# Rescheduling of the first sweep: W1 unit loads and splits, weight centring and the b0 load, and gate transposes interleaved into the tile sums

A Trainium2 kernel in raw Bass, reviewed for correctness before it was run.

## The reference

~~~python
import numpy as np
import jax
import jax.numpy as jnp
def _softmax(x, axis=-1):
    return jax.nn.softmax(x, axis=axis)
def _gelu(x):
    return jax.nn.gelu(x, approximate=True)
def _silu(x):
    return jax.nn.silu(x)
def _sigmoid(x):
    return jax.nn.sigmoid(x)
def _layernorm(x, axis=-1, eps=1e-05):
    m = jnp.mean(x, axis=axis, keepdims=True)
    v = jnp.var(x, axis=axis, keepdims=True)
    return (x - m) / jnp.sqrt(v + eps)
def _scatter_add(tgt, idx, src, axis=0):
    return tgt.at[idx].add(src)
def _segment_sum(src, seg, n):
    return jax.ops.segment_sum(src, seg, n)
kernel_name = 'mk_adj_ffn_d2_adj_r2_b4b8c9'
def setup_inputs(seed: int=0):
    np.random.seed(seed)
    _w = jnp.asarray
    def _rec_inputs():
        import jax
        import jax.numpy as jnp
        _gk = jax.random.key(seed)
        x = -0.0002928 + 1 * jax.random.normal(jax.random.fold_in(_gk, 1), (4096, 256), jnp.float32)
        _w = (1.0 + jnp.arange(4096, dtype=jnp.float32)) ** (-0.5)
        _w = _w / _w.mean()
        _pij = jnp.clip(0.00195312 * _w[:, None] * _w[None, :], 0.0, 1.0)
        _a = jax.random.uniform(jax.random.fold_in(_gk, 2), (4096, 4096)) < _pij
        _a = jnp.logical_or(_a, jnp.eye(4096, dtype=bool))
        _af = _a.astype(jnp.float32)
        adj = _af
        return (x, adj)
    x, adj = _rec_inputs()
    def _L0_gnn_setup():
        import jax, jax.numpy as jnp
        import numpy as np
        N = 4096
        F_IN = 256
        F_OUT = 256
        DENSITY = 0.01
        key = jax.random.key(seed)
        k_x, k_adj, k_w, k_b = jax.random.split(key, 4)
        input_features = jax.random.normal(k_x, (N, F_IN), dtype=jnp.float32)
        adj = (jax.random.uniform(k_adj, (N, N)) < DENSITY).astype(jnp.float32)
        idx = jnp.arange(N)
        adj = adj.at[idx, idx].set(1.0)
        W = jax.random.normal(k_w, (F_IN, F_OUT), dtype=jnp.float32) / np.sqrt(F_IN)
        b = jax.random.normal(k_b, (F_OUT,), dtype=jnp.float32) * 0.01
        return {'input_features': input_features, 'adj': adj, 'W': W, 'b': b}
    _L0_gnn_all = _L0_gnn_setup()
    _L0_gnn_in = {k: v for k, v in _L0_gnn_all.items() if k in ('W', 'b')}
    del _L0_gnn_all
    def _L0_ffn_setup():
        import jax, jax.numpy as jnp
        import numpy as np
        D_MODEL, D_FF, N_EXPERTS, TOP_K = (256, 1024, 8, 2)
        key = jax.random.key(seed)
        ks = jax.random.split(key, 7)
        B, S = (2, 1024)
        x = jax.random.normal(ks[0], (B, S, D_MODEL), dtype=jnp.float32)
        s1 = 1.0 / np.sqrt(D_MODEL)
        s2 = 1.0 / np.sqrt(D_FF)
        Wg = jax.random.normal(ks[1], (D_MODEL, N_EXPERTS), dtype=jnp.float32) * s1
        bg = jnp.zeros((N_EXPERTS,), dtype=jnp.float32)
        W1 = jax.random.normal(ks[2], (N_EXPERTS, D_MODEL, D_FF), dtype=jnp.float32) * s1
        b1 = jax.random.normal(ks[3], (N_EXPERTS, D_FF), dtype=jnp.float32) * s1
        W2 = jax.random.normal(ks[4], (N_EXPERTS, D_FF, D_MODEL), dtype=jnp.float32) * s2
        b2 = jax.random.normal(ks[5], (N_EXPERTS, D_MODEL), dtype=jnp.float32) * s2
        return {'x': x, 'Wg': Wg, 'bg': bg, 'W1': W1, 'b1': b1, 'W2': W2, 'b2': b2}
    _L0_ffn_all = _L0_ffn_setup()
    _L0_ffn_in = {k: v for k, v in _L0_ffn_all.items() if k in ('Wg', 'bg', 'W1', 'b1', 'W2', 'b2')}
    del _L0_ffn_all
    def _L1_gnn_setup():
        import jax, jax.numpy as jnp
        import numpy as np
        AVG_DEG = 32
        key = jax.random.key(seed)
        k1, k2, k3 = jax.random.split(key, 3)
        N, D_IN, D_OUT = (4096, 256, 256)
        x = jax.random.normal(k1, (N, D_IN), dtype=jnp.float32)
        u = jax.random.uniform(k2, (N, N), dtype=jnp.float32)
        A = (u < AVG_DEG / (2.0 * N)).astype(jnp.float32)
        A = A + A.T
        A = jnp.clip(A, 0.0, 1.0) * (1.0 - jnp.eye(N, dtype=jnp.float32))
        W = jax.random.normal(k3, (D_OUT, D_IN), dtype=jnp.float32) * (1.0 / np.sqrt(D_IN))
        b = jnp.zeros((D_OUT,), dtype=jnp.float32)
        return {'x': x, 'A': A, 'W': W, 'b': b}
    _L1_gnn_all = _L1_gnn_setup()
    _L1_gnn_in = {k: v for k, v in _L1_gnn_all.items() if k in ('W', 'b')}
    del _L1_gnn_all
    def _L1_ffn_setup():
        import jax, jax.numpy as jnp
        import numpy as np
        MARK_AX = 0
        OPCODE_BASE = 16
        OP_SHL = OPCODE_BASE + 23
        OP_SHR = OPCODE_BASE + 24
        ALU_LO = 64
        ALU_HI = 80
        AX_CARRY_LO = 96
        OUTPUT_LO = 128
        OUTPUT_HI = 144
        B, SEQ, D = (8, 16384, 256)
        key = jax.random.key(seed)
        ks = jax.random.split(key, 6)
        x = jax.random.uniform(ks[0], (B, SEQ, D), dtype=jnp.float32) * 0.4
        mark = (jax.random.uniform(ks[1], (B, SEQ)) < 0.75).astype(jnp.float32)
        op_sel = jax.random.randint(ks[2], (B, SEQ), 0, 3)
        lo = jax.random.randint(ks[3], (B, SEQ), 0, 16)
        hi = jax.random.randint(ks[4], (B, SEQ), 0, 16)
        sa = jax.random.randint(ks[5], (B, SEQ), 0, 16)
        oh = lambda idx: jax.nn.one_hot(idx, 16, dtype=jnp.float32)
        x = x.at[..., MARK_AX].set(mark)
        x = x.at[..., OP_SHL].set((op_sel == 1).astype(jnp.float32))
        x = x.at[..., OP_SHR].set((op_sel == 2).astype(jnp.float32))
        x = x.at[..., ALU_LO:ALU_LO + 16].set(oh(lo))
        x = x.at[..., ALU_HI:ALU_HI + 16].set(oh(hi))
        x = x.at[..., AX_CARRY_LO:AX_CARRY_LO + 16].set(oh(sa))
        return {'x_bd': x}
    _L1_ffn_all = _L1_ffn_setup()
    _L1_ffn_in = {k: v for k, v in _L1_ffn_all.items() if k in ()}
    del _L1_ffn_all
    return {'x': x, 'adj': adj, 'L0_gnn_W': _L0_gnn_in['W'], 'L0_gnn_b': _L0_gnn_in['b'], 'L0_ffn_Wg': _L0_ffn_in['Wg'], 'L0_ffn_bg': _L0_ffn_in['bg'], 'L0_ffn_W1': _L0_ffn_in['W1'], 'L0_ffn_b1': _L0_ffn_in['b1'], 'L0_ffn_W2': _L0_ffn_in['W2'], 'L0_ffn_b2': _L0_ffn_in['b2'], 'L1_gnn_W': _L1_gnn_in['W'], 'L1_gnn_b': _L1_gnn_in['b']}
def reference(x, adj, L0_gnn_W, L0_gnn_b, L0_ffn_Wg, L0_ffn_bg, L0_ffn_W1, L0_ffn_b1, L0_ffn_W2, L0_ffn_b2, L1_gnn_W, L1_gnn_b):
    import jax
    import jax.numpy as jnp
    def _L0_gnn_ref(input_features, adj, W, b):
        import jax, jax.numpy as jnp
        import numpy as np
        N = 4096
        F_IN = 256
        F_OUT = 256
        DENSITY = 0.01
        A = (adj != 0).astype(input_features.dtype)
        hidden = input_features @ W + b
        deg = jnp.sum(A, axis=0)
        return A @ hidden / deg[:, None]
    def _L0_ffn_ref(x, Wg, bg, W1, b1, W2, b2):
        import jax, jax.numpy as jnp
        import numpy as np
        D_MODEL, D_FF, N_EXPERTS, TOP_K = (256, 1024, 8, 2)
        B, S, D = x.shape
        xt = x.reshape(B * S, D)
        gate_logits = xt @ Wg + bg
        gate_scores = jax.nn.softmax(gate_logits, axis=-1)
        topk_scores, topk_idx = jax.lax.top_k(gate_scores, TOP_K)
        topk_scores = topk_scores / jnp.sum(topk_scores, axis=-1, keepdims=True)
        combine = jnp.sum(jax.nn.one_hot(topk_idx, N_EXPERTS, dtype=xt.dtype) * topk_scores[..., None], axis=1)
        h = jax.nn.gelu(jnp.einsum('td,edf->etf', xt, W1) + b1[:, None, :], approximate=False)
        expert_out = jnp.einsum('etf,efd->etd', h, W2) + b2[:, None, :]
        out = jnp.einsum('te,etd->td', combine, expert_out)
        return out.reshape(B, S, D)
    def _L1_gnn_ref(x, A, W, b):
        import jax, jax.numpy as jnp
        import numpy as np
        AVG_DEG = 32
        N = A.shape[0]
        A_t = A + jnp.eye(N, dtype=A.dtype)
        deg = jnp.sum(A_t, axis=1)
        d_inv_sqrt = jnp.where(deg > 0, jax.lax.rsqrt(deg), 0.0)
        adj_norm = A_t * d_inv_sqrt[:, None] * d_inv_sqrt[None, :]
        h = adj_norm @ x
        out = h @ W.T + b
        return jax.nn.relu(out)
    def _L1_ffn_ref(x_bd):
        import jax, jax.numpy as jnp
        import numpy as np
        MARK_AX = 0
        OPCODE_BASE = 16
        OP_SHL = OPCODE_BASE + 23
        OP_SHR = OPCODE_BASE + 24
        ALU_LO = 64
        ALU_HI = 80
        AX_CARRY_LO = 96
        OUTPUT_LO = 128
        OUTPUT_HI = 144
        B, SEQ, D = (8, 16384, 256)
        hot = x_bd > 0.5
        first16 = lambda off: jnp.argmax(hot[..., off:off + 16], axis=-1).astype(jnp.int32)
        lo = first16(ALU_LO)
        hi = first16(ALU_HI)
        sa = first16(AX_CARRY_LO)
        val = lo + 16 * hi
        shl = jnp.left_shift(val, sa) & 255
        shr = jnp.right_shift(val, sa)
        mark = hot[..., MARK_AX]
        is_shl = hot[..., OP_SHL]
        is_shr = jnp.logical_and(hot[..., OP_SHR], jnp.logical_not(is_shl))
        act_shl = jnp.logical_and(mark, is_shl)
        act_shr = jnp.logical_and(mark, is_shr)
        active = jnp.logical_or(act_shl, act_shr)
        res = jnp.where(act_shl, shl, jnp.where(act_shr, shr, 0))
        res = jnp.clip(res, 0, 255)
        rlo = res & 15
        rhi = res >> 4
        amp = 2.0 * active.astype(x_bd.dtype)
        add_lo = amp[..., None] * jax.nn.one_hot(rlo, 16, dtype=x_bd.dtype)
        add_hi = amp[..., None] * jax.nn.one_hot(rhi, 16, dtype=x_bd.dtype)
        out = x_bd.at[..., OUTPUT_LO:OUTPUT_LO + 16].add(add_lo)
        out = out.at[..., OUTPUT_HI:OUTPUT_HI + 16].add(add_hi)
        return out
    x = x + _L0_gnn_ref(_layernorm(x, axis=-1), adj, L0_gnn_W, L0_gnn_b)
    x = x + _L0_ffn_ref(_layernorm(x, axis=-1)[None], L0_ffn_Wg, L0_ffn_bg, L0_ffn_W1, L0_ffn_b1, L0_ffn_W2, L0_ffn_b2)[0]
    x = x + _L1_gnn_ref(_layernorm(x, axis=-1), adj, L1_gnn_W, L1_gnn_b)
    x = x + _L1_ffn_ref(_layernorm(x, axis=-1)[None])[0]
    return x
_drawn_inputs = setup_inputs
def setup_inputs(seed=0):
    import zlib
    import numpy as np
    out = dict(_drawn_inputs(seed))
    spreads = {'L0_ffn_bg': (0.0, 0.1), 'L1_gnn_b': (0.0, 0.1)}
    factors = {}
    for name, (base, spread) in spreads.items():
        noise = np.random.default_rng([zlib.crc32(name.encode()), seed]).standard_normal(out[name].shape)
        drawn = base * np.exp(spread * noise) if base else spread * noise
        out[name] = jnp.asarray(drawn.astype(out[name].dtype))
    for name, factor in factors.items():
        out[name] = (out[name] * factor).astype(out[name].dtype)
    return out
~~~

## The kernel before

This version passed the check below.

Parts that the change does not touch are left out, as marked.

~~~python
import concourse.bass as bass
from concourse import mybir
P = 128
T = 4096
NT = T // P
D = 256
DC = D // P
F = 1024
FC = F // P
E = 8
G = 8
NG = NT // G
SWEEP = 1024
NS = T // SWEEP
OT = SWEEP // P
RING = 8
NJG = NT // RING
RING2 = 16
EARLY = 4
HALF_SWEEP = 512
IB = SWEEP // HALF_SWEEP
SLOT = 256
SR = SLOT // P
OWN = E // SR
MAX_SLOTS = OWN + (2 * T + E * (SLOT - P - 1)) // SLOT
MAX_PAIRS = (MAX_SLOTS + 1) // 2
BLOCKS = 2 * MAX_PAIRS * SR
WS = 64.0
YS = 256.0
EPS = 1e-5
# ... lines 31 to 34 left out
ALU = mybir.AluOpType
ACT = mybir.ActivationFunctionType
AX = mybir.AxisListType.X
ds = bass.ds
UNITS = 2 * E * DC
W2_UNIT0 = E * DC
LATE_UNIT0 = 28
LATE_ROWS_UNIT = 24
MIDDLE_RING = 4
LAST_SLOT = 2 * MAX_PAIRS
ROW = D + E
HOTS = 4
XN_RING = 8
FLAG = 1.875
SUM_SCALE = 0.25
# ... lines 50 to 62 left out
def program(nc, x, adjT, W0, b0, Wg, bg, W1, b1t, W2, b2, WL, bL, identity, upper, out):
    ln_rows = nc.dram_tensor("ln_rows", [T + P, ROW], F32, kind="Internal").ap()
    x_rows = nc.dram_tensor("x_rows", [T + P, D], F32, kind="Internal").ap()
    end = nc.sbuf_usable_end - 32
    bottom = -(-nc.sbuf_base // 64) * 64
    X_AT = (end - NT * D * 4) // 64 * 64
    W_AT = X_AT + NT * D * 4 - UNITS * 2 * 1024 * 2
# ... lines 70 to 135 left out
    WORK_AT = keep.at
# ... lines 137 to 141 left out
    AFTER_AGG = work.at
    HALF_UNIT = 512
# ... lines 144 to 148 left out
    LATE_AT = W_AT - 16384
    adj_early = [Region(LATE_AT + k * 4096, W_AT)(f"adj_early{k}", [P, SWEEP], F32) for k in range(EARLY)]
    W2_u = W2.rearrange("e (h f p) d -> (e h) p f d", p=P, f=FC // 2)
    pb = [nc.alloc_psum_tensor(f"bank{i}", [P, 512], F32) for i in range(8)]
    sems = {}
    def sem(name):
        if name not in sems:
            sems[name] = nc.alloc_semaphore(name)
# ... lines 157 to 185 left out
    SUM_AT = w.at
# ... lines 187 to 189 left out
    SUMS_END = w.at
# ... lines 191 to 193 left out
    SHARED_AT = w.at
    unit_f = [w(f"unit_f{i}", [P, 1024], F32) for i in range(2)]
    w_f = w("w_f", [P, 2, DC, D], F32)
    w0_end = w("w0_end", [P, D], F32)
    wg_sb = w("wg_sb", [P, DC, E], F32)
# ... lines 199 to 242 left out
    weights = [(ident[:, :], identity),
               (w_f[:, 0, :, :], W0.rearrange("(c p) n -> p c n", p=P)),
               (w_f[:, 1, :, :], WL.rearrange("(c p) n -> p c n", p=P)),
               (w0_end[:, :], W0[D - 1:D, :].partition_broadcast(P)),
               (wg_sb[:, :, :], Wg.rearrange("(c p) n -> p c n", p=P)),
               (wg_end[:, :], Wg[D - 1:D, :].partition_broadcast(P))]
    consts = [(before[:, :], upper),
              (bL_all[:, :], bL.rearrange("(a n) -> a n", a=1).partition_broadcast(P)),
              (bg_all[:, :], bg.rearrange("(a n) -> a n", a=1).partition_broadcast(P)),
              (b1_sb[:, :], b1t)]
    x_v = x.rearrange("(n p) d -> p n d", p=P)
    adj_v = adjT.rearrange("(j p) i -> j p i", p=P)
    W1_unit = W1.rearrange("e (c p) f -> (e c) p f", p=P)
    mine = lambda s: pb[4 * (s % 2):4 * (s % 2) + 4]
    other = lambda s: pb[4 * ((s + 1) % 2):4 * ((s + 1) % 2) + 4]
    late = other(NS - 1) + mine(NS - 1)
    LAST = D - 1
    BIG = 3.0e38
    UNIT_AT = {}
    for s, at in ((0, range(5, 30, 8)), (1, range(4, 30, 5)), (2, range(4, 30, 5))):
        for j in at:
            UNIT_AT[s, j] = len(UNIT_AT)
    assert len(UNIT_AT) == W2_UNIT0 and NS == 4 and RING == G
    def unit_out(u, h):
        return w1_v[:, u, h, :, :]
    def unit_in(t):
        return unit_f[t][:, :].rearrange("p (h f) -> p h f", h=2)
    def middle_stage(u):
        return stage[(u - W2_UNIT0) % MIDDLE_RING]
    def place(n):
        return rows_early[:, n % 4, :] if n < NT // 2 else rows_late[:, n - NT // 2, :]
    def out_row(n, first_tile, tiles, table):
        return table[n * P:(n + tiles) * P, :].rearrange("(n p) d -> p n d", p=P)
    def over_tiles(ap):
        return ap.unsqueeze(1).broadcast_to([P, NT, E])
    def over_experts(ap):
        return ap.unsqueeze(2).broadcast_to([P, NT, E])
    AHEAD = 4
# ... lines 281 to 285 left out
    def gather(pool, indices, at):
        for r in range(SR):
            pool.indirect_dma_start(rows[:, r, :], None, ln_rows[:, :],
                                    bass.IndirectOffsetOnAxis(ap=indices[:, at + r:at + r + 1], axis=0)
                                    ).then_inc(sem("rows_loaded"), 16)
    XT_FROM, XT_EACH, ROWS_OUT_AT, ROWS_OUT_LAST = 20, 3, 4, 20
    PIECES = ((0, 2), (2, 6), (8, 8), (16, 8), (24, 8))
    with nc.Block(no_gpsimd_drain=True) as block:
        @block.sync
        def _(sp):
            def load_unit(u):
                sp.wait_ge(sem("unit_lo"), u + 1)
                sp.dma_start(unit_f[u % 2][:, :], W1_unit[u]).then_inc(sem(f"unit_loaded{u % 2}"), 16)
            for s in range(NS):
                for j in range(NT):
                    sp.wait_ge(sem("adj_used"), s * NT + j + 1)
                    sp.wait_ge(sem("deg_ready"), s * NT + j + 1)
                    sp.dma_start(adj_f[j % RING][:, :], adj_v[j, :, s * SWEEP:(s + 1) * SWEEP]).then_inc(sem(f"adj_full{j % RING}"), 16)
                    if (s, j) == (0, 3):
                        for dst, src in weights:
                            sp.dma_start(dst, src).then_inc(sem("weights_loaded"), 16)
                    if (s, j) in UNIT_AT:
                        load_unit(UNIT_AT[s, j])
                if s == 0:
                    for dst, src in consts:
                        sp.dma_start(dst, src).then_inc(sem("consts_loaded"), 16)
            def store_x1(g):
                sp.wait_ge(sem("x1_ready"), (g + 1) * G)
                sp.dma_start(x_rows[g * G * P:(g + 1) * G * P, :].rearrange("(n p) d -> p n d", p=P), agg[:, g * G:(g + 1) * G, :]
                             ).then_inc(sem("x1_stored"), 16)
            def store_rows(g):
                sp.wait_ge(sem("rows_lo_ready"), (g + 1) * G)
                k = g * G - NT // 2
                sp.dma_start(ln_rows[g * G * P:(g + 1) * G * P, 0:D].rearrange("(n p) d -> p n d", p=P), rows_late[:, k:k + G, :].bitcast(F32)
                             ).then_inc(sem("late_stored"), 16)
            def load_middle_unit(u):
                k = u - W2_UNIT0
                if k >= MIDDLE_RING:
                    sp.wait_ge(sem("middle_lo"), k - MIDDLE_RING + 1)
                sp.dma_start(middle_stage(u)[:, :].rearrange("p (f d) -> p f d", d=D), W2_u[k]
                             ).then_inc(sem(f"middle_loaded{k % MIDDLE_RING}"), 16)
            for k in range(4):
# ... lines 328 to 356 left out
        def _(pool):
            pool.memset(feat0[:, :, 0, LAST:D], 1.0).then_inc(sem("ones_set"), 1)
            pool.memset(feat0[:, :, 1, LAST:D], 0.0).then_inc(sem("ones_set"), 1)
            pool.memset(ones16[:, :], 1.0).then_inc(sem("ones_set"), 1)
            pool.memset(zeros16[:, :], 0.0).then_inc(sem("ones_set"), 1)
            pool.memset(w0s[:, :, :, D:D + 2], 0.0).then_inc(sem("ones_set"), 1)
            pool.memset(zrow[:, :], 0.0).then_inc(sem("zrow_set"), 1)
            pool.memset(ones[:, :], 1.0).then_inc(sem("ones_set"), 1)
            pool.iota(val_i[:, 0:NT // 2], [[P, NT // 2]], base=-T // 2, channel_multiplier=1).then_inc(sem("numbers_set"), 1)
            pool.iota(val_i[:, NT // 2:NT], [[P, NT // 2]], base=1, channel_multiplier=1).then_inc(sem("numbers_set"), 1)
            pool.iota(count_i[:, :], [[1, P]], base=0, channel_multiplier=0).then_inc(sem("numbers_set"), 1)
            pool.iota(step16_i[:, :], [[1, 16]], base=0, channel_multiplier=0).then_inc(sem("numbers_set"), 1)
            pool.iota(spare_i[:, :], [[1, 1]], base=T // 2, channel_multiplier=1).then_inc(sem("numbers_set"), 1)
            pool.iota(slots_i[:, :], [[SLOT, 2 * MAX_PAIRS]], base=0, channel_multiplier=0).then_inc(sem("numbers_set"), 1)
            def split_row(n):
                pool.wait_ge(sem("hid_hi_ready"), n + 1)
                pool.tensor_tensor(feat0[:, n, 1, 0:LAST], xn_ring[:, n % XN_RING, 0:LAST], feat0[:, n, 0, 0:LAST], ALU.subtract
                                   ).then_inc(sem("hid_lo_ready"), 1)
            pool.sem_inc(sem("hid_lo_ready"), 2)
            for n in range(NT):
                split_row(n)
            pool.wait_ge(sem("weights_loaded"), 16 * len(weights))
            pool.wait_ge(sem("ones_set"), 6)
            pool.tensor_copy(w0s[:, 0, DC - 1, D:D + 1], ident[:, LAST % P:LAST % P + 1]).then_inc(sem("pick_set"), 1)
            pool.wait_ge(sem("w0_centred"), 1)
            pool.dma_start(w_f[LAST % P:LAST % P + 1, 0, DC - 1, :], b0.rearrange("(a n) -> a n", a=1)).then_inc(sem("b0_loaded"), 16)
            pool.wait_ge(sem("zrow_set"), 1)
            pool.dma_start(ln_rows[T:, :], zrow[:, :]).then_inc(sem("spare_zeroed"), 16)
            pool.dma_start(x_rows[T:, :], zrow[:, 0:D]).then_inc(sem("spare_zeroed"), 16)
            pool.wait_ge(sem("spare_zeroed"), 32)
            def load_x_again(m):
                if m >= G // 2:
                    pool.wait_ge(sem("x1_ready"), 2 * m + 2 - G)
                k = 2 * m % G
                pool.dma_start(x_ring[:, k:k + 2, :], x_v[:, 2 * m:2 * m + 2, :]).then_inc(sem(f"x_again{m % (G // 2)}"), 16)
            def low_row(n):
                pool.wait_ge(sem("rows_hi_ready"), n + 1)
                pool.tensor_tensor(place(n)[:, D:2 * D], xn8[:, n % G, :], place(n)[:, 0:D], ALU.subtract
                                   ).then_inc(sem("rows_lo_ready"), 1)
            def store_pair(n):
                pool.wait_ge(sem("rows_lo_ready"), n + 2)
                pool.dma_start(ln_rows[n * P:(n + 2) * P, 0:D].rearrange("(n p) d -> p n d", p=P), rows_early[:, n % 4:n % 4 + 2, :].bitcast(F32)
                               ).then_inc(sem(f"early_stored{n // 2 % 2}"), 16)
            pool.wait_ge(sem("unit_lo"), W2_UNIT0 + 2)
# ... lines 401 to 427 left out
            pool.wait_ge(sem("x1_stored"), 16 * NG)
            pool.indirect_dma_start(warm_row[:, :], None, x[:, :], bass.IndirectOffsetOnAxis(ap=spare_i[:, 0:1], axis=0)
                                    ).then_inc(sem("warmed"), 16)
            pool.wait_ge(sem("mix_stored"), 16)
# ... lines 432 to 437 left out
        def _(v):
# ... lines 439 to 442 left out
            def row_factors(g):
# ... lines 444 to 453 left out
                st.wait()
                v.tensor_scalar(var[:, part], mv0[:, part, 1], EPS, None, ALU.add).then_inc(sem("n0_var_ready"), 1)
                v.wait_ge(sem("n0_std_ready"), g + 1)
                st.link(v.reciprocal(r[:, part], root[:, part]))
# ... lines 458 to 462 left out
            def rows(g):
                at, tiles = PIECES[g]
                for n in range(at, at + tiles):
                    if n >= XN_RING:
                        v.wait_ge(sem("hid_lo_ready"), n + 1 + 2 - XN_RING)
                    v.tensor_scalar(xn_ring[:, n % XN_RING, :], agg[:, n, :], mv0[:, n, 0:1], r[:, n:n + 1], ALU.subtract, ALU.mult
                                    ).then_inc(sem("xn_ready"), 1)
            def split_unit(u):
                v.wait_ge(sem("unit_hi"), u + 1)
                v.scalar_tensor_tensor(out=unit_out(u, 1), in0=unit_in(u % 2), scalar=WS, in1=unit_out(u, 0),
# ... lines 473 to 480 left out
            def take_rows(n):
# ... lines 482 to 484 left out
                v.tensor_copy(agg[:, n, :], bank[:, 0:D]).then_inc(sem("agg_taken"), 1)
            def centre_weights():
                v.wait_ge(sem("weights_loaded"), 16 * len(weights))
                v.tensor_tensor(w_f[:, 0, :, :], w_f[:, 0, :, :], w0_end[:, :].unsqueeze(1).broadcast_to([P, DC, D]), ALU.subtract
                                ).then_inc(sem("w0_centred"), 1)
                v.tensor_copy(ident16[:, :], ident[:, :]).then_inc(sem("ident16_ready"), 1)
                v.tensor_tensor(wgx[:, :, :], wg_sb[:, :, :], wg_end[:, :].unsqueeze(1).broadcast_to([P, DC, E]), ALU.subtract
                                ).then_inc(sem("wgx_ready"), 1)
                v.wait_ge(sem("wgx_ready"), 1)
                v.tensor_scalar(wgx16[:, :, 0, :], wgx[:, :, :], WS, None, ALU.mult).then_inc(sem("wgx_ready"), 1)
                v.wait_ge(sem("wgx_ready"), 2)
                v.scalar_tensor_tensor(out=wgx16[:, :, 1, :], in0=wgx[:, :, :], scalar=WS, in1=wgx16[:, :, 0, :],
# ... lines 497 to 500 left out
            def split_w0():
                for k, ws in enumerate((w0s, wLs)):
                    v.wait_ge(sem("w_hi_ready"), k + 1)
                    v.scalar_tensor_tensor(out=ws[:, 1, :, 0:D], in0=w_f[:, k, :, :], scalar=WS, in1=ws[:, 0, :, 0:D],
                                           op0=ALU.mult, op1=ALU.subtract).then_inc(sem("w_lo_ready"), 1)
            def take_w0T():
                v.wait_ge(sem("w0T_ps_ready"), 1)
                v.tensor_copy(w0T[:, :, :].rearrange("p c n -> p (c n)"), pb[7][:, :]).then_inc(sem("w0T_ready"), 1)
            def split_w0g():
                v.wait_ge(sem("w0g_ps_ready"), 1)
                w0g = pb[7][:, 0:DC * E].rearrange("p (c e) -> p c e", c=DC)
                v.tensor_scalar(w0s[:, 0, :, D + 2:W0C], w0g, WS, None, ALU.mult).then_inc(sem("w0g_ready"), 1)
                v.wait_ge(sem("w0g_ready"), 1)
                v.scalar_tensor_tensor(out=w0s[:, 1, :, D + 2:W0C], in0=w0g, scalar=WS, in1=w0s[:, 0, :, D + 2:W0C],
# ... lines 515 to 522 left out
                st = Steps(v, sem("v_xg"))
                v.wait_ge(sem("xT_used"), NT)
                sums = pb[6][:, :].rearrange("p (n h e) -> p n h e", n=NT, h=2)
                st.link(v.tensor_copy(xg[:, :, :], sums[:, :, 0, :]))
                st.link(v.tensor_tensor(xg[:, :, :], sums[:, :, 1, :], xg[:, :, :], ALU.add))
                st.link(v.scalar_tensor_tensor(out=t1[:, :], in0=var[:, :], scalar=1.0 / WS, in1=r[:, :], op0=ALU.mult, op1=ALU.mult))
                v.tensor_tensor(xg[:, :, :], xg[:, :, :], over_experts(t1[:, :]), ALU.mult).then_inc(sem("xg_taken"), 1)
            def take_numbers():
                v.wait_ge(sem("numbers_set"), 6)
                v.wait_ge(sem("consts_loaded"), 16 * len(consts))
                for dst, src in ((val, val_i), (count16, count_i), (spare, spare_i), (before16, before)):
                    v.tensor_copy(dst[:, :], src[:, :]).then_inc(sem("numbers_taken"), 1)
                for e in range(E):
                    v.memset(rev[:, e:e + 1], float(E - e)).then_inc(sem("numbers_taken"), 1)
                    v.memset(own_at[:, e:e + 1], float(P * e)).then_inc(sem("numbers_taken"), 1)
            for g in range(len(PIECES)):
                row_factors(g)
                rows(g)
            centre_weights()
            split_unit(0)
            split_unit(1)
            for n in range(NT):
                take_transposed(n)
                if n == 10:
                    take_w0T()
                    split_w0()
                if n == 18:
                    split_unit(2)
            split_w0g()
            take_x_gates()
            split_unit(3)
            take_numbers()
            for s in (1, 2):
                low_sums(s - 1)
                u = UNIT_AT[s, 4]
                split_unit(u)
                for k in range(OT):
                    take_rows((s - 1) * OT + k)
                    if k % 2:
                        split_unit(u + 1 + k // 2)
                split_unit(u + 5)
            st = Steps(v, sem("v_norm1"))
            def degrees(at, tiles):
                part = slice(at, at + tiles)
                v.wait_ge(sem("deg_ready"), RING + 3 * NT + at + tiles)
                st.link(v.tensor_reduce(dg[:, part], degp[:, :, part].rearrange("p s j -> p j s"), AX, ALU.add))
                st.link(v.tensor_scalar(dg[:, part], dg[:, part], WS * FLAG * SUM_SCALE, None, ALU.mult))
                st.link(v.reciprocal(rdeg[:, part], dg[:, part]))
            def x_pair(n):
                if n % 2 == 0:
                    m = n // 2
                    v.wait_ge(sem(f"x_again{m % (G // 2)}"), m // (G // 2) * 16 + 16)
            def add_mean(n):
                x_pair(n)
                v.scalar_tensor_tensor(out=agg[:, n, :], in0=agg[:, n, :], scalar=rdeg[:, n:n + 1], in1=x_ring[:, n % G, :],
                                       op0=ALU.mult, op1=ALU.add).then_inc(sem("x1_ready"), 1)
            def add_late_mean(n, bank):
                x_pair(n)
                v.wait_ge(sem("agg_ps_ready"), n + 1)
# ... lines 582 to 585 left out
            def row_stats(n):
# ... lines 587 to 589 left out
                st.did(v.bn_stats(stats[:, n % G, :], agg[:, n, :]))
            def row_roots(g, meanwhile=None):
                part = slice(g * G, (g + 1) * G)
                st.wait()
# ... lines 594 to 596 left out
                st.wait()
                v.tensor_scalar(ve[:, :], mv[:, :, 1], EPS, None, ALU.add).then_inc(sem("n1_var_ready"), 1)
                if meanwhile is not None:
                    meanwhile()
                v.wait_ge(sem("n1_std_ready"), g + 1)
# ... lines 602 to 627 left out
            for k in range(G + 1):
                if k % 4 == 0 and k < G:
                    degrees(2 * G + k, 4)
                if k < G:
# ... lines 632 to 674 left out
            st.did(v.tensor_tensor(key, inside, running[:, 0:NT, :], ALU.add))
            st.link(v.tensor_scalar(need_i, running[:, NT, :], float(SLOT - 1 - P), None, ALU.add))
            st.link(v.tensor_single_scalar(need_i, need_i, -SLOT, ALU.bitwise_and))
            st.link(v.tensor_copy(need, need_i))
# ... lines 679 to 705 left out
            BATCHES = 2 * NT // HOTS
            for q in range(BATCHES):
# ... lines 708 to 714 left out
                if q == BATCHES // 2:
                    v.wait_ge(sem("exp_ready"), 1)
                    st.link(v.tensor_scalar(share[0], gap_exp[:, :], 1.0, None, ALU.add))
                    st.link(v.reciprocal(share[1], share[0]))
                    st.link(v.tensor_tensor(share[2], gap_exp[:, :], share[1], ALU.mult))
# ... lines 720 to 728 left out
            st.did(v.scalar_tensor_tensor(out=tokens[:, 0:BLOCKS], in0=found, scalar=float(T // 2), in1=lack,
                                          op0=ALU.add, op1=ALU.add))
            st.did(v.tensor_scalar(tokens[:, BLOCKS:BLOCKS + 4 * SR], spare[:, 0:1].broadcast_to([P, 4 * SR]), float(T // 2), None, ALU.add))
            st.wait()
            v.sem_inc(sem("tokens_ready"), 1)
# ... lines 734 to 736 left out
            st.link(v.tensor_reduce(slots_f, past, AX, ALU.add))
            st.did(v.tensor_scalar(table[:, 0:2 * MAX_PAIRS], slots_f, float(E - 1), None, ALU.min))
            st.link(v.tensor_scalar(table[:, LAST_SLOT:LAST_SLOT + 1], end_at[:, E - 1:E], -1.0, None, ALU.add))
            st.link(v.tensor_single_scalar(table[:, LAST_SLOT:LAST_SLOT + 1], table[:, LAST_SLOT:LAST_SLOT + 1],
                                           SLOT.bit_length() - 1, ALU.arith_shift_right))
        @block.scalar
        def _(a):
# ... lines 744 to 751 left out
            def high_row(n):
                a.wait_ge(sem("xn_ready"), n + 1)
                a.copy(feat0[:, n, 0, 0:LAST], xn_ring[:, n % XN_RING, 0:LAST]).then_inc(sem("hid_hi_ready"), 1)
            def add_degree(s, j):
                a.wait_ge(sem(f"adj_full{j % RING}"), (s * (NT // RING) + j // RING) * 16 + 16)
# ... lines 757 to 789 left out
            def next_high_rows(n, until):
                for n in range(n, until):
                    starts = [at for at, tiles in PIECES]
                    if n in starts:
                        row_roots(starts.index(n))
                    high_row(n)
            next_high_rows(0, 4)
            for j in range(NT):
                next_high_rows(min(NT, 4 + j * 4 // 3), min(NT, 4 + (j + 1) * 4 // 3))
                add_degree(0, j)
                if j == 23:
                    a.wait_ge(sem("b0_loaded"), 16)
                    for k, ws in enumerate((w0s, wLs)):
                        a.mul(ws[:, 0, :, 0:D], w_f[:, k, :, :], WS).then_inc(sem("w_hi_ready"), 1)
            for s in (1, 2):
                high_sums(s - 1)
# ... lines 806 to 808 left out
            for j in range(NT):
                add_degree(3, j)
                if j in (13, 21, 30):
                    late_root((13, 21, 30).index(j))
                if 15 <= j < 23:
                    high_late_row(j - 15)
# ... lines 815 to 837 left out
            for k in range(4, 6):
                high_middle(W2_UNIT0 + k)
            for n in range(3 * G, NT):
                normalise(n)
                high_late_row(n)
            for k in range(6, 8):
                high_middle(W2_UNIT0 + k)
            a.wait_ge(sem("gap_ready"), 1)
            a.activation(gap_exp[:, :], gap[:, :], ACT.Exp).then_inc(sem("exp_ready"), 1)
            for u in range(W2_UNIT0 + 8, LATE_UNIT0):
                high_middle(u)
            a.wait_ge(sem("middle_lo"), LATE_UNIT0 - W2_UNIT0)
            a.wait_ge(sem("late_loaded"), 16 * (UNITS - LATE_UNIT0))
            for k in range(UNITS - LATE_UNIT0):
                a.mul(experts[:, LATE_UNIT0 + k, 0, :], late_stage[k][:, :], WS).then_inc(sem("late_hi"), 1)
        @block.tensor
        def _(pe):
            pe.sem_inc(sem("adj_used"), RING)
            def tile_sums(s, j):
                pe.wait_ge(sem(f"adj_full{j % RING}"), (s * (NT // RING) + j // RING) * 16 + 16)
                if s == 0:
                    pe.wait_ge(sem("hid_lo_ready"), j + 1 + 2)
                for h in range(2):
                    for c in range(DC):
                        for ib in range(IB):
                            last = pe.matmul(mine(s)[ib * DC + c][:, :], feat0[:, j, h, c * P:(c + 1) * P],
                                             adj_0[j % RING][:, ib * HALF_SWEEP:(ib + 1) * HALF_SWEEP],
                                             start=(j == 0 and h == 0), stop=(j == NT - 1 and h == 1))
                last.then_inc(sem("adj_used"), 1)
            def rows_out(n, bank):
                k = n % OT
                project(pe, bank[:, 0:W0C], sum_hi, sum_lo, slice(k * P, (k + 1) * P), w0s, W0C).then_inc(sem("agg_ps_ready"), 1)
            def transpose_row(n):
                pe.wait_ge(sem("hid_lo_ready"), n + 1 + 2)
                if n >= 2:
                    pe.wait_ge(sem("xT_ready"), n - 1)
                dst = pb[4 + n % 2][:, 0:D].bitcast(F16).rearrange("p (h c n) -> p h c n", h=2, c=DC)
                for h in range(2):
                    for c in range(DC):
                        last = pe.transpose(dst[:, h, c, :], feat0[:, n, h, c * P:(c + 1) * P], ident16[:, :])
                last.then_inc(sem("xT_ps_ready"), 1)
            def gate_row(n):
                pe.wait_ge(sem("xT_ready"), n + 1)
                k = 0
# ... lines 882 to 887 left out
                last.then_inc(sem("xT_used"), 1)
            def weight_work(j):
                if j == 10:
                    pe.wait_ge(sem("weights_loaded"), 16 * len(weights))
                    for c in range(DC):
                        last = pe.matmul(pb[7][:, 0:E], ones[:, :], wg_sb[:, c, :], start=(c == 0), stop=(c == DC - 1))
                    last.then_inc(sem("wg_sum_ready"), 1)
                if j == 21:
                    pe.wait_ge(sem("b0_loaded"), 16)
                    pe.wait_ge(sem("wgc_ready"), 1)
                    for kc in range(DC):
                        for c in range(DC):
                            last = pe.transpose(pb[7][:, kc * D + c * P:kc * D + (c + 1) * P], w_f[:, 0, c, kc * P:(kc + 1) * P], ident[:, :])
                    last.then_inc(sem("w0T_ps_ready"), 1)
                if j == 30:
                    pe.wait_ge(sem("w0T_ready"), 1)
                    for c in range(DC):
                        for kc in range(DC):
                            last = pe.matmul(pb[7][:, c * E:(c + 1) * E], w0T[:, kc, c * P:(c + 1) * P], wgc[:, kc, :],
                                             start=(kc == 0), stop=(kc == DC - 1))
                    last.then_inc(sem("w0g_ps_ready"), 1)
            pe.wait_ge(sem("ones_set"), 6)
            pe.wait_ge(sem("hid_hi_ready"), 1)
            for j in range(NT):
                tile_sums(0, j)
                weight_work(j)
                if j == XT_FROM:
                    pe.wait_ge(sem("ident16_ready"), 1)
                    pe.wait_ge(sem("wgx_ready"), 3)
                if j >= XT_FROM:
                    for n in range((j - XT_FROM) * XT_EACH, min(NT, (j - XT_FROM + 1) * XT_EACH)):
                        transpose_row(n)
                        if n:
                            gate_row(n - 1)
            gate_row(NT - 1)
            for s in range(1, NS):
                if s == 1:
                    pe.wait_ge(sem("xg_taken"), 1)
                    pe.wait_ge(sem("w0g_ready"), 2)
                else:
                    pe.wait_ge(sem("agg_taken"), (s - 1) * OT + 4)
                at = ROWS_OUT_LAST if s == NS - 1 else ROWS_OUT_AT
                for j in range(NT):
                    tile_sums(s, j)
                    if at <= j < at + OT:
                        n = (s - 1) * OT + j - at
                        if j == at:
                            pe.wait_ge(sem("w_lo_ready"), 2)
                            pe.wait_ge(sem("pick_set"), 1)
                            pe.wait_ge(sem("sum_lo_ready"), s * 4)
                        if s < NS - 1:
                            pe.wait_ge(sem("agg_taken"), n + 1)
                        elif n >= 2 * OT + 4:
# ... lines 941 to 970 left out
    FQ = FC // 2
# ... lines 972 to 974 left out
    UH = 1024 // D
    def shares_of(e):
        return [(e[0], 0, SLOT)] if e[0] is e[1] else [(e[r], r * P, P) for r in range(SR)]
    with nc.Block(no_gpsimd_drain=True) as block:
        @block.sync
# ... lines 980 to 986 left out
        def _(pool):
            pool.sem_inc(sem("y_free"), SR)
            def add_rows(r):
                pool.indirect_dma_start(x_rows[:, :], bass.IndirectOffsetOnAxis(ap=token[:, r:r + 1], axis=0),
                                        y[:, r, :], None, compute_op=ALU.add).then_inc(sem("landed"), 16)
            def landed_until(s, r):
                pool.wait_ge(sem("landed"), (s * SR + r) * 16 + 16)
# ... lines 994 to 1001 left out
            def scaled(s, r):
                pool.wait_ge(sem("y_scaled"), (s + 1) * SR + r + 1)
                pool.sem_inc(sem("waited"), 1)
            assert SR == 2 and AHEAD == 4
            last = pool.value_load(table[0:1, LAST_SLOT:LAST_SLOT + 1], min_val=2 * T // SLOT - 1, max_val=MAX_SLOTS - 1)
            for s in range(AHEAD - 1):
# ... lines 1008 to 1030 left out
        def _(pe):
# ... lines 1032 to 1041 left out
            def experts_of(s):
                if isinstance(s, int) and s < OWN:
                    return [s * SR + r for r in range(SR)]
                return [pe.value_load(table[0:1, ds(s, 1)], min_val=0, max_val=E - 1)] * SR
# ... lines 1046 to 1058 left out
            def second_layer(s, e, q):
                pe.wait_ge(sem("act_h_ready"), s * FQ + q + 1 + FQ)
                for k in range(2):
                    f = 2 * q + k
                    for ah, wh in ((0, 0), (0, 1), (1, 0)):
                        for r in range(SR):
                            last = pe.matmul(pb[6 + r][:, 0:D], act_h[:, ah, f, r * P:(r + 1) * P],
                                             experts[:, ds(e[r] * DC + (W2_UNIT0 + f // UH), 1), wh,
                                                     (f % UH) * D:(f % UH + 1) * D].rearrange("p a n -> p (a n)"),
                                             start=(f == 0 and (ah, wh) == (0, 0)), stop=(f == FC - 1 and ah == 1))
                last.then_inc(sem("act_h_used"), 1)
            def second_layer_may_begin(s, e):
# ... lines 1071 to 1125 left out
        def _(v):
# ... lines 1127 to 1129 left out
            def experts_of(s):
                if isinstance(s, int) and s < OWN:
                    return [s * SR + r for r in range(SR)]
                return [v.value_load(table[0:1, ds(s, 1)], min_val=0, max_val=E - 1)] * SR
# ... lines 1134 to 1141 left out
            def next_rows(s):
                e = experts_of(s)
                v.wait_ge(sem("rT_ps_ready"), s + 1)
                if e[0] is e[1]:
                    last = v.tensor_copy(gates[:, ds(s * SR, SR)], rows[:, :, ds(D + e[0], 1)].rearrange("p r a -> p (r a)"))
                else:
                    for r in range(SR):
                        last = v.tensor_copy(gates[:, s * SR + r:s * SR + r + 1], rows[:, r, D + e[r]:D + e[r] + 1])
# ... lines 1150 to 1165 left out
            def scale_y(s):
                v.wait_ge(sem("y_taken"), s + 2)
                v.wait_ge(sem("gates_taken"), s + 1)
                for r in range(SR):
                    v.wait_ge(sem("y_free"), s * SR + r + 1)
                    v.tensor_scalar(y[:, r, :], y_f[:, r, :], gates[:, ds(s * SR + r, 1)], None, ALU.mult
                                    ).then_inc(sem("y_scaled"), 1)
            st = Steps(v, sem("v_root"))
            def count_inputs():
                st.link(v.tensor_scalar(cnt[:, :], tail[:, :, 0], 1.0 / (FLAG * SUM_SCALE), 1.0, ALU.mult, ALU.add))
                v.tensor_scalar(root_in[:, :], cnt[:, :], 1e-30, None, ALU.max).then_inc(sem("cnt_ready"), 1)
            def count_roots():
                v.wait_ge(sem("cnt_root"), 1)
# ... lines 1179 to 1183 left out
                st.link(v.scalar_tensor_tensor(out=dinv[:, :], in0=cnt[:, :], scalar=0.0, in1=root[:, :],
                                               op0=ALU.is_gt, op1=ALU.mult))
                st.did(v.tensor_scalar(dinv_y[:, :], dinv[:, :], 1.0 / (YS * FLAG * SUM2_SCALE * WS), None, ALU.mult))
                st.did(v.tensor_scalar(grow[:, :], ident[:, :], 254.0, 1.0, ALU.mult, ALU.add))
                st.link(v.tensor_copy(step16[:, :], step16_i[:, :]))
                for k in range(3):
                    st.did(v.tensor_scalar(rank[:, k * 16:(k + 1) * 16], step16[:, :], -16.0, None, ALU.add))
                st.did(v.memset(eps_col[:, :], EPS))
            v.sem_inc(sem("w2_parts"), LATE_UNIT0 - W2_UNIT0)
# ... lines 1193 to 1233 left out
    LOOKED = 112
# ... lines 1235 to 1251 left out
    MARK, OP_SHL, OP_SHR, ALU_LO, OUTPUT_LO = 0, 39, 40, 64, 128
    assert ALU_LO + 48 == LOOKED
    GROUPS = ((0, 8), (8, 8), (16, 8), (24, 4), (28, 4))
    LAST_GROUP = len(GROUPS) - 1
    assert sum(tiles for _, tiles in GROUPS) == NT
    ROWS_FROM = 3
# ... lines 1258 to 1268 left out
    def bank_of(s, k):
        return last_banks[k] if s == LAST_GROUP else other(s + 1)[k % 4]
    with nc.Block(no_gpsimd_drain=True) as block:
        @block.sync
        def _(sp):
# ... lines 1274 to 1287 left out
            for s in range(len(GROUPS)):
                for j in range(16 if s == 0 else 0, NT):
                    load_tile(s, j)
            at, tiles = GROUPS[LAST_GROUP]
# ... lines 1292 to 1325 left out
        def _(v):
            v.sem_inc(sem("proj_ready"), 4)
            v.sem_inc(sem("x3_ready"), 2)
            def factors(st, tiles, tag, turn):
# ... lines 1330 to 1337 left out
                v.wait_ge(sem(tag + "var_ready"), turn + 1)
                st.link(v.tensor_scalar(ve[:, part], mv[:, part, 1], EPS, None, ALU.add))
                v.wait_ge(sem(tag + "std_ready"), turn + 1)
                st.link(v.reciprocal(rstd[:, part], std[:, part]))
# ... lines 1342 to 1362 left out
            def finish_rows(s, st):
# ... lines 1364 to 1369 left out
                if s:
                    v.wait_ge(sem("out_made"), n)
                st.did(v.tensor_scalar(factor[:, part], rstd[:, part], 1.0, None, ALU.add))
                v.scalar_tensor_tensor(out=shift[:, part], in0=mv[:, part, 0], scalar=-1.0, in1=rstd[:, part],
                                       op0=ALU.mult, op1=ALU.mult).then_inc(sem("factors_ready"), 1)
                st.wait()
                hot_s, top_s, idx_is = hot[:, part, :], top[:, part, :], idx_i[:, part, :]
                st.did(v.scalar_tensor_tensor(out=hot_s, in0=z[:, part, ALU_LO:ALU_LO + 48], scalar=0.5,
                                              in1=rank[:, :].unsqueeze(1).broadcast_to([P, tiles, 48]),
                                              op0=ALU.is_gt, op1=ALU.mult))
                st.did(v.tensor_scalar(flag[:, part, 0], z[:, part, MARK], 0.5, None, ALU.is_gt))
                st.link(v.tensor_scalar(flag[:, part, 1:3], z[:, part, OP_SHL:OP_SHR + 1], 0.5, None, ALU.is_gt))
                st.did(v.tensor_reduce(top_s, hot_s.rearrange("p g (t k) -> p g t k", t=3), AX, ALU.min))
# ... lines 1383 to 1463 left out
        def _(pe):
            pe.sem_inc(sem("adj_g_used"), RING2)
            pe.wait_ge(sem("x_loaded0"), 32)
            keep_busy(pe, pb[7], 18)
            def tile_sums(s, j):
                b = slot_of(s, j)
                pe.wait_ge(sem(f"adj_g_full{b}"), loads_of(s, j))
# ... lines 1471 to 1499 left out
def kernel(x, adj, L0_gnn_W, L0_gnn_b, L0_ffn_Wg, L0_ffn_bg, L0_ffn_W1, L0_ffn_b1, L0_ffn_W2, L0_ffn_b2, L1_gnn_W, L1_gnn_b):
# ... lines 1501 to 1517 left out
    args = [nc.dram_tensor(k, a.shape, mybir.dt.from_np(a.dtype), kind="ExternalInput").ap() for k, a in arrays.items()]
    out = nc.dram_tensor("out", (T, D), F32, kind="ExternalOutput").ap()
# ... lines 1520 to 1523 left out
~~~

## The change

The change smooths the first adjacency sweep. Only two W1 units are prepared during sweep 0 and seven in each of sweeps 1 and 2, and the weights are centred between the fourth and fifth row pieces instead of after the last. The b0 row is loaded from the sync queue once the centring is done, so it no longer waits behind the Pool engine's row splits. On the tensor engine the row transposes and gate products are placed between the matmul groups of a tile, so that the array keeps working while the vector engine evacuates transposes.

~~~diff
--- before.py
+++ after.py
@@ -258,9 +258,9 @@
     late = other(NS - 1) + mine(NS - 1)
     LAST = D - 1
     BIG = 3.0e38
     UNIT_AT = {}
-    for s, at in ((0, range(5, 30, 8)), (1, range(4, 30, 5)), (2, range(4, 30, 5))):
+    for s, at in ((0, range(12, 30, 12)), (1, range(4, 30, 4)), (2, range(4, 30, 4))):
         for j in at:
             UNIT_AT[s, j] = len(UNIT_AT)
     assert len(UNIT_AT) == W2_UNIT0 and NS == 4 and RING == G
     def unit_out(u, h):
@@ -305,8 +305,11 @@
                         for dst, src in weights:
                             sp.dma_start(dst, src).then_inc(sem("weights_loaded"), 16)
                     if (s, j) in UNIT_AT:
                         load_unit(UNIT_AT[s, j])
+                    if (s, j) == (0, 24):
+                        sp.wait_ge(sem("w0_centred"), 1)
+                        sp.dma_start(w_f[LAST % P:LAST % P + 1, 0, DC - 1, :], b0.rearrange("(a n) -> a n", a=1)).then_inc(sem("b0_loaded"), 16)
                 if s == 0:
                     for dst, src in consts:
                         sp.dma_start(dst, src).then_inc(sem("consts_loaded"), 16)
             def store_x1(g):
@@ -377,10 +380,8 @@
                 split_row(n)
             pool.wait_ge(sem("weights_loaded"), 16 * len(weights))
             pool.wait_ge(sem("ones_set"), 6)
             pool.tensor_copy(w0s[:, 0, DC - 1, D:D + 1], ident[:, LAST % P:LAST % P + 1]).then_inc(sem("pick_set"), 1)
-            pool.wait_ge(sem("w0_centred"), 1)
-            pool.dma_start(w_f[LAST % P:LAST % P + 1, 0, DC - 1, :], b0.rearrange("(a n) -> a n", a=1)).then_inc(sem("b0_loaded"), 16)
             pool.wait_ge(sem("zrow_set"), 1)
             pool.dma_start(ln_rows[T:, :], zrow[:, :]).then_inc(sem("spare_zeroed"), 16)
             pool.dma_start(x_rows[T:, :], zrow[:, 0:D]).then_inc(sem("spare_zeroed"), 16)
             pool.wait_ge(sem("spare_zeroed"), 32)
@@ -537,21 +538,19 @@
                     v.memset(own_at[:, e:e + 1], float(P * e)).then_inc(sem("numbers_taken"), 1)
             for g in range(len(PIECES)):
                 row_factors(g)
                 rows(g)
-            centre_weights()
-            split_unit(0)
-            split_unit(1)
+                if g == 3:
+                    centre_weights()
             for n in range(NT):
                 take_transposed(n)
                 if n == 10:
                     take_w0T()
                     split_w0()
-                if n == 18:
-                    split_unit(2)
+                if n in (14, 24):
+                    split_unit((14, 24).index(n))
             split_w0g()
             take_x_gates()
-            split_unit(3)
             take_numbers()
             for s in (1, 2):
                 low_sums(s - 1)
                 u = UNIT_AT[s, 4]
@@ -559,9 +558,10 @@
                 for k in range(OT):
                     take_rows((s - 1) * OT + k)
                     if k % 2:
                         split_unit(u + 1 + k // 2)
-                split_unit(u + 5)
+                for k in (5, 6):
+                    split_unit(u + k)
             st = Steps(v, sem("v_norm1"))
             def degrees(at, tiles):
                 part = slice(at, at + tiles)
                 v.wait_ge(sem("deg_ready"), RING + 3 * NT + at + tiles)
@@ -852,14 +852,16 @@
                 a.mul(experts[:, LATE_UNIT0 + k, 0, :], late_stage[k][:, :], WS).then_inc(sem("late_hi"), 1)
         @block.tensor
         def _(pe):
             pe.sem_inc(sem("adj_used"), RING)
-            def tile_sums(s, j):
+            def tile_sums(s, j, between=None):
                 pe.wait_ge(sem(f"adj_full{j % RING}"), (s * (NT // RING) + j // RING) * 16 + 16)
                 if s == 0:
                     pe.wait_ge(sem("hid_lo_ready"), j + 1 + 2)
                 for h in range(2):
                     for c in range(DC):
+                        if between is not None and h + c:
+                            between(h * DC + c - 1)
                         for ib in range(IB):
                             last = pe.matmul(mine(s)[ib * DC + c][:, :], feat0[:, j, h, c * P:(c + 1) * P],
                                              adj_0[j % RING][:, ib * HALF_SWEEP:(ib + 1) * HALF_SWEEP],
                                              start=(j == 0 and h == 0), stop=(j == NT - 1 and h == 1))
@@ -908,19 +910,19 @@
                     last.then_inc(sem("w0g_ps_ready"), 1)
             pe.wait_ge(sem("ones_set"), 6)
             pe.wait_ge(sem("hid_hi_ready"), 1)
             for j in range(NT):
-                tile_sums(0, j)
-                weight_work(j)
                 if j == XT_FROM:
                     pe.wait_ge(sem("ident16_ready"), 1)
                     pe.wait_ge(sem("wgx_ready"), 3)
-                if j >= XT_FROM:
-                    for n in range((j - XT_FROM) * XT_EACH, min(NT, (j - XT_FROM + 1) * XT_EACH)):
+                def row_gates(k):
+                    n = (j - XT_FROM) * XT_EACH + k
+                    if n < NT:
                         transpose_row(n)
-                        if n:
-                            gate_row(n - 1)
-            gate_row(NT - 1)
+                    if 0 < n <= NT:
+                        gate_row(n - 1)
+                tile_sums(0, j, row_gates if j >= XT_FROM else None)
+                weight_work(j)
             for s in range(1, NS):
                 if s == 1:
                     pe.wait_ge(sem("xg_taken"), 1)
                     pe.wait_ge(sem("w0g_ready"), 2)
~~~

## The check

The check is the build for the chip, then a run in the instruction-level simulator with its race detector on. The run must end, and the outputs must be finite and agree with the reference within bounds. The ways it can end:

A. it passes
B. a data race: two accesses to the same memory (SBUF, PSUM or DRAM) that nothing orders, a PSUM bank conflict among them
C. a semaphore race: a wait that different increments can meet, or an increment or clear that is not ordered with a wait and can change what the wait sees
D. deadlock or hang: instructions wait on each other for ever, whether the build finds the cycle, the simulator stops, or the run times out
E. NaN or inf turns up in an output or on the way
F. wrong values: finite, but they differ from the reference by more than the check allows
G. a read of memory that was never written or still holds another tile's data, or an access out of bounds
H. the build refuses the kernel: no space, an operand or instruction that the hardware rules do not allow, or a check of the builder such as low-precision accumulation
I. the chip stops the program with an error

## The review, before the run

**Unit counts.** `range(12, 30, 12)` gives 12 and 24. `range(4, 30, 4)` gives seven values, 4 to 28. The total is 2+7+7 = 16, so the assert on `W2_UNIT0` holds. `UNIT_AT[1, 4]` is 2 and `UNIT_AT[2, 4]` is 9. VectorE splits 0 and 1 at n = 14 and 24. In each later sweep it splits u, then u+1 to u+4 at odd k, then u+5 and u+6. That is sixteen splits in ascending order, so Pool's wait for `unit_lo` at `W2_UNIT0 + 2` is met, given the initial 2 which that number implies.

**Unit buffers.** `load_unit(u)` waits for `unit_lo >= u + 1`, so unit u-2 has been split before `unit_f[u % 2]` is overwritten.
- Unit 2 at (1,4) needs split 0, which follows transpose row 14 in tile 24. SP already needs tile (0,28) used there.
- Unit 3 at (1,8) needs split 1, which follows row 24 in tile 28. SP needs 33 tiles done there.
- Unit 8 at (1,28) needs split 6, which follows `take_rows(7)`. PE produced that row at j = 11.
- Units 9 and 10 need splits 7 and 8, which need nothing from sweep 2.
- Unit 15 at (2,28) needs split 13, after row 15.

None of these waits closes a cycle.

**b0.** SP waits for `w0_centred` after loading tile (0,24). At that point it needs 17 tiles and 17 degrees (`adj_used`, `deg_ready` >= 25, eight preset). PE first wants `b0_loaded` in `weight_work(21)` and ScalarE after degree 23, both later than that requirement. The centring write to `w_f` finishes before the DMA, and both PE and ScalarE wait for `b0_loaded` before they read it; VectorE's `split_w0` reads it behind ScalarE's `w_hi_ready`. Only one DMA increments that semaphore. Pool's remaining work does not read `w_f`.

**Centring between pieces 3 and 4.** `rows(3)` needs Pool's split of row 15, which ScalarE feeds by its j = 8. The end of the centring apparently waits for the gate-weight sum of `weight_work(10)`. That needs row 10 (ScalarE j = 5) and tile 10 (three tiles used, three degrees). ScalarE blocks on `row_roots(4)` only at j = 15, so PE reaches tile 10 first. Then `row_factors(4)` runs and frees ScalarE. PE's `wgx_ready` and `ident16_ready` waits, now ahead of tile 20, depend only on this.

**Interleaving in `tile_sums`.** `between` is called for (h,c) = (0,1), (1,0), (1,1) with k = 0, 1, 2, which matches `XT_EACH`. Rows 0 to 31 are transposed at j = 20 to 30. n = 32 occurs at j = 30, k = 2 and performs `gate_row(31)`, so `xT_used` reaches 32. Larger n does nothing. The closure reads `j` within its own iteration.

**PSUM.** Tile sums stay in banks 0–3, transposes in 4 and 5, gate sums in 6 and weight work in 7. The PSUM skill page makes a start flag clear written-bits only in its own bank, so the open groups in 0–3 survive. Transpose n still waits for evacuation n-2. Sweep 1 takes banks 4–7 only after `xg_taken` and `w0g_ready`.

**Mid-tile waits.** PE can now stall inside a tile on VectorE.
- At n = 10 VectorE needs `w0T_ps_ready`. `weight_work(21)` now follows rows 3–5, but row 10 is in tile 23, so it still comes first.
- `split_w0` needs ScalarE past j = 23, hence b0 and tile (0,23), which needs only 16 used tiles.
- Split 1 needs the high half of unit 1, loaded at (0,24).
- Row 31's split, needed in tile 30, comes from ScalarE j = 20.

**Numerics.** The order of accumulation within each bank is unchanged.

**Least trust.** ScalarE's high-unit step is not shown. If it follows `UNIT_AT`, with the small offset that the old j = 29 allowed, 24 and 28 both fit. A hard-coded schedule there would deadlock. Memory overlays in the omitted allocations are a smaller risk, because centring now precedes the last piece.

Chances: A 0.87, B 0.04, C 0.01, D 0.05, E 0.005, F 0.01, G 0.005, H 0.01, I 0.00.
Forecast: A.

## The result

The version passed the check. It also gave the right result on a Trainium2 chip.

## Which parts matter

Each of these was run through the same check:

- the change without its part at lines 262 to 262 (from `for s, at in ((0, range(5, 30, 8)), (1, range(4, 30, 5)), (2, range(4,`) of the kernel before: was refused by the build ("IndexError: index 16 for dimension 1 is out of range [0, 16) for [128, 16, 2, 2, 512]. Note bass does not support negative indexing. /   line 438, in program: @block.vector /   line 563, in _: split_unit(u + k)")
- the change without its part at lines 309 to 382 (from `if s == 0:`) of the kernel before: passed the check
- the change without its part at lines 541 to 553 (from `centre_weights()`) of the kernel before: deadlocked ("DeadlockException: Deadlock detected! / simulate(): machine quiescent with 22 timeline(s) still parked — deadlock: /   core 0 I-1192: parked on SemWait { wait: SyncWait { sync_type: semaphore, id: 165, ant_name: Some("unit_hi"), wait_mode: sem_ge_imm, wait_value: Some(3), wait_reg: None }, receive_overhead_ns: 7 }")

## Why

**Unit schedule: three places must agree.** `UNIT_AT` says when SP loads a unit. VectorE's `split_unit` calls must follow the same division, and no load may wait for PE work that the split of the same unit holds up.
- The new ranges give 2, 7 and 7 units. `UNIT_AT[1, 4]` is 2 and `UNIT_AT[2, 4]` is 9.
- VectorE splits 0 and 1 in sweep 0. In each of the next two sweeps it splits `u` to `u + 4` and then `u + 5` and `u + 6`, which gives 2–8 and 9–15.

**Run with the old `UNIT_AT` line restored.** The old ranges give 4, 6 and 6 units, so `u` is 4 and then 10. The last call of the second pass is `split_unit(16)`. The build refused it: "index 16 for dimension 1 is out of range [0, 16)". Units 2 and 3 would also never have been split. The assert on `len(UNIT_AT)` cannot see this, because both sets of ranges sum to 16.

**Run with VectorE's old sweep-0 order restored.** It deadlocked on `unit_hi` with value 3. By `v.wait_ge(sem("unit_hi"), u + 1)` that is `split_unit(2)`, which the old code calls after `take_transposed(18)`. Each side in code order:
- VectorE stands after row 18, with rows 19 to 31 still to take.
- PE reaches row n = 20 at tile 26, k = 2. There `row_gates` calls `gate_row(19)`, which waits for `xT_ready` >= 20. If `take_transposed` adds one per row (its lines are left out), the value is 19. Tile (0,26) therefore never finishes, and `adj_used` stays at 8 + 26 = 34.
- SP loads unit 2 only at (1,4), behind `adj_used` >= 37. It already stops at (1,2), which needs 35.

VectorE thus waits for a unit that SP loads later. SP waits for tile (0,26), and PE waits in that tile for VectorE. Only the PE and SP stops are counted out from the code; the message names the `unit_hi` wait alone.

**Why the full change does not close this cycle.** The only unit splits among the transposes are those of units 0 and 1, after rows 14 and 24. SP loads them at (0,12) and (0,24), which need 5 and 17 tiles used. Row 24 is transposed in tile 28, so SP is not held by the tile that PE is in. Unit 2 is split after `low_sums(0)`, once all rows are taken.

**b0.** Both placements pass. With the DMA left on Pool, it follows 32 `split_row` calls. ScalarE has fed the last of these by its j = 20, before it waits for `b0_loaded` at j = 23. PE waits for it at j = 21, while ScalarE's j = 20 needs only 13 tiles used. The move to SP is therefore a scheduling choice. In both placements `w0_centred` orders the write of `w_f` before the DMA, and `b0_loaded` orders the DMA before the readers.

**Interleaved rows.** `between` runs three times per tile, which equals `XT_EACH`. Tile 30 with k = 2 gives n = 32: no transpose, but `gate_row(31)`. So `xT_used` reaches `NT`, for which VectorE waits. A bound of `n < NT` on the gate would leave it at 31 (not run).

**PSUM.** The open sums of sweep 0 use banks 0–3. The transposes use banks 4 and 5, and VectorE reads the gate sums from bank 6. The Trainium skill's "PSUM — Partial Sum Buffer" says that a start flag clears written-bits only in its own bank, so work placed in the middle of a tile leaves the sums intact.

**Not settled.** No run shown removes the interleaving, the new `u + k` loop or the early centring by itself. ScalarE's handling of the units is left out above. No timings are shown, so nothing here says whether the change is faster.

## On a chip

The version also gave the right result on a Trainium2 chip, so for that result no question is open; this rests on the reported run, whose number of repeats is not shown. The Trainium skill's "PSUM — Partial Sum Buffer" says the chip does not arbitrate between engines in one bank and quadrant, so the semaphores that keep matmuls and evacuations apart must hold under the chip's own timing. Nothing shown gives the speed on the chip.

## The review in hindsight

The forecast was right. The deciding step was counting units and their buffers with numbers: "The total is 2+7+7 = 16", `UNIT_AT[1, 4]` is 2 and `UNIT_AT[2, 4]` is 9, followed by the splits in ascending order. It then set each load against the split it needs, as in "Unit 2 at (1,4) needs split 0, which follows transpose row 14 in tile 24. SP already needs tile (0,28) used there." These are the counts on which the two failing runs turn: one ran out of units, and the other put a split ahead of its load.

The section on mid-tile waits also looked in the right place. It saw that "PE can now stall inside a tile on VectorE", which by the count under Why is how the deadlock in the partial run closes.

One step is thin: "Split 1 needs the high half of unit 1, loaded at (0,24)" stops without a count. Both numbers stand elsewhere in the review but are not put together there: under b0, SP needs 17 tiles used at (0,24), and under unit buffers, row 24 is in tile 28.

The place given least trust was ScalarE's hidden unit step, with deadlock as the feared outcome. The full version shows that this step fits the new schedule. The deadlock that did appear in a partial run was at VectorE's wait on `unit_hi`.

## What to carry to other kernels

When a load schedule changes, recount every consumer that derives an index from it. A total that still matches an assert says nothing about the split per sweep, as the refused build shows. For each wait placed inside another stream of work, find the trip that loads the data and the count that loader waits for. If that count needs the work which the wait is holding up, the kernel deadlocks, as the run with the old split order did.
